# A change to a kernel

A Trainium2 kernel in Tile. Each change is traced through the code before it is run; then its result is given, and at the end why.

## The inputs

From the reference program:

~~~python
kernel_name = 'mk_gnn_resnorm_d2_gnn_r8_920a73'
~~~

The reference program's inputs, by name, type and shape:

~~~text
x: float32 [6250, 160]
src: int32 [200000]
dst: int32 [200000]
edge_attr_10: float32 [200000, 10]
edge_attr_4: float32 [200000, 4]
node_vec1: float32 [6250, 1]
L0_gnn_W1: float32 [64, 64]
L0_gnn_W2: float32 [32, 64]
L0_gnn_W3: float32 [64, 32]
L0_gnn_W4: float32 [32, 32]
L0_gnn_W5: float32 [32, 32]
L0_gnn_Ws: float32 [64, 64]
L0_gnn_Wv: float32 [32, 32]
L1_gnn_W_si0: float32 [64, 64]
L1_gnn_W_si1: float32 [32, 32]
L1_gnn_W_l1_0: float32 [64, 64]
L1_gnn_W_l1_1: float32 [32, 32]
L1_gnn_W_l2_00: float32 [64, 64]
L1_gnn_W_l2_10: float32 [32, 64]
L1_gnn_W_l2_01: float32 [64, 32]
L1_gnn_W_l2_11: float32 [32, 32]
L1_gnn_W_fc1: float32 [10, 100]
L1_gnn_W_fc2: float32 [100, 192]
~~~

## The kernel

This version passes the check below. Parts that the changes do not touch are left out, as marked.

~~~python
import math
from contextlib import ExitStack
import concourse.bass as bass
import concourse.tile as tile
from concourse import bass_isa, mybir
from concourse.bass import ds
from concourse.masks import make_identity
from concourse._compat import with_exitstack
F32 = mybir.dt.float32
BF16 = mybir.dt.bfloat16
I32 = mybir.dt.int32
AF = mybir.ActivationFunctionType
ALU = mybir.AluOpType
AX = mybir.AxisListType
PSUM = bass.MemoryType.PSUM
P = 128
N = 6250
E = 200000
D = 160
M0, M1 = 64, 32
J = 4
CH = P * J
NCH = -(-E // CH)
NB = -(-N // P)
EPS = 1e-5
UNROLL = 4
# ... lines 27 to 30 left out
LIN_S = 1.0 / math.sqrt(M0)
LIN_V = 1.0 / math.sqrt(M1)
FC_SCALE = math.sqrt(2.0) / math.sqrt(10.0) / math.sqrt(100.0)
L2_SCALE = 0.5 / math.sqrt(M0 + M1) / math.sqrt(16.0)
W = 32
NW = N + W + 2
HALF = 312
NWIN = HALF + 2 * (NCH - HALF)
WIDTHS = ((3, 32), (128, 16), (208, 24), (HALF, 32), (NCH, 24))
GRING = 8
PREPARE = 8
LEADS = 67
ROWS = 17
SIZES = (31, 31, 31, 31, 31, 31, 23, 23, 23, 19, 19, 19, 31, 31, 17)
COPIES = 8
LEAD = 3
def expected(node, sign):
    f = math.sqrt(min(1.0, node / N))
    return (E * f + sign * 5.0 * math.sqrt(E * f * (1.0 - f))) / CH
def opening(b):
    return max(0, math.floor(expected(P * b, -1.0)))
def closing(b):
    return min(NCH - 1, math.ceil(expected(P * (b + 1), 1.0)) - 1)
def interleaved():
    units, groups = HALF // 8, list(range(HALF, NCH, 4))
    order = []
    for u in range(units):
        order += range(8 * u, 8 * u + 8)
        while len(groups) > 3 and (17 - (len(groups) - 3) + 1) * units <= (u + 1) * 18:
            order += range(groups[0], min(groups.pop(0) + 4, NCH))
    for g in groups:
        order += range(g, min(g + 4, NCH))
    return order
ORDER = interleaved()
POS = {c: i for i, c in enumerate(ORDER)}
LATE = next(b for b in range(NB) if opening(b) >= HALF)
def closings():
    last = -3
    at = {}
    for i, b in sorted((max(POS[c] for c in range(opening(b), closing(b) + 1)), b) for b in range(NB)):
        last = at[b] = max(i, last + 3)
    return at
CLOSE = closings()
def floor_of(c):
    done = [b for b in range(NB) if CLOSE[b] < POS[c]]
    near = [b for b in done if (b >= LATE) == (c >= HALF)] or [b for b in done if b < LATE]
    return P * (max(near) + 1) if near else 0
def group(c):
    first = 0
    for n in SIZES:
        if c < first + n:
            return first, n
        first += n
def windows(c):
    return (c,) if c < HALF else (HALF + 2 * (c - HALF), HALF + 2 * (c - HALF) + 1)
def width(c):
    return next(w for end, w in WIDTHS if c < end)
@with_exitstack
def gnn_kernel(ctx: ExitStack, tc: tile.TileContext, x, src, dst, ea, sh, avec,
# ... lines 90 to 93 left out
    keep = ctx.enter_context(tc.tile_pool(name="keep", bufs=1))
    rel = keep.tile([P, NCH, J], F32, name="rel")
    srcs = keep.tile([P, NCH, J], I32, name="srcs")
    low = keep.tile([1, NWIN + 1], I32, name="low")
    fits = keep.tile([1, 1], I32, name="fits")
    ident = keep.tile([P, P], F32, name="ident")
    iota = keep.tile([P, W], F32, name="iota")
    early = keep.tile([P, 2, J, D], F32, name="early")
    ahead = {}
    with tc.manual_schedule(), tc.tile_pool(name="ends", bufs=1) as ep:
        dsts = ep.tile([P, NCH, J], I32, name="dsts")
        closed = ep.tile([1, NWIN], F32, name="closed")
        wide = ep.tile([1, NWIN], F32, name="wide")
        def fill(row, chunk, end, value):
            if chunk < end:
                nc.vector.memset(row[:, windows(chunk)[0]:windows(end - 1)[-1] + 1], float(value))
        begin = 0
        for c in range(1, NCH + 1):
            if c == NCH or floor_of(c) != floor_of(begin):
                fill(closed, begin, c, floor_of(begin))
                begin = c
        for (end, w), begin in zip(WIDTHS, (0,) + tuple(e for e, _ in WIDTHS)):
            fill(wide, begin, end, w)
        nc.scalar.dma_start(srcs, src)
        nc.sync.dma_start(dsts, dst)
        nc.gpsimd.iota(iota, pattern=[[1, W]], base=0, channel_multiplier=0,
                       allow_small_or_imprecise_dtypes=True)
        make_identity(nc, ident)
        ahead[0] = gathered(nc, early[:, 0], srcs, x, 0)
        nc.vector.tensor_copy(rel, dsts)
        mm = ep.tile([P, 2, NWIN], F32, name="mm")
# ... lines 125 to 127 left out
        for rows, wins, chunks in parts:
# ... lines 129 to 131 left out
        mx = ep.tile([P, 2, NWIN], F32, name="mx")
        nc.gpsimd.partition_all_reduce(mx.rearrange("p a c -> p (a c)"), mm.rearrange("p a c -> p (a c)"),
                                       P, bass_isa.ReduceOp.max)
        ahead[1] = gathered(nc, early[:, 1], srcs, x, 1)
        nc.vector.memset(low, 0)
        lowf = ep.tile([1, NWIN], F32, name="lowf")
        nc.vector.tensor_scalar(lowf, mx[0:1, 1, :], -1.0, 0.0, op0=ALU.mult, op1=ALU.max)
        nc.vector.tensor_scalar(low[:, 0:NWIN], lowf, float(N), None, op0=ALU.min)
        far = ep.tile([1, 5], F32, name="far")
        span = ep.tile([1, NWIN], F32, name="span")
# ... lines 142 to 146 left out
        nc.vector.tensor_add(closed, closed, mx[0:1, 1, :])
        nc.vector.tensor_reduce(far[:, 4:5], closed, AX.X, ALU.max)
        lim = ep.tile([1, 5], F32, name="lim")
        for i, v in enumerate((0, P * LATE, N + 1, 1, 1)):
            nc.vector.memset(lim[:, i:i + 1], float(v))
        nc.vector.tensor_tensor(far, far, lim, op=ALU.is_lt)
        nc.vector.tensor_reduce(fits, far, AX.X, ALU.min)
        for rows, wins, chunks in parts:
            n = chunks.stop - chunks.start
            nc.vector.tensor_tensor(rel[rows, chunks, :], rel[rows, chunks, :],
                                    mx[rows, 1, wins][:, :, None].to_broadcast([rows.stop - rows.start, n, J]),
                                    op=ALU.add)
    go = nc.values_load(fits[0:1, 0:1], min_val=0, max_val=1,
                        skip_runtime_bounds_check_because="a comparison's result")
    with tc.If(go > 0) as both:
        windowed(tc, x, srcs, rel, low, ident, iota, early, ahead, ea, sh, avec, *weights, out)
    with both.Else():
        general(tc, x, srcs, rel, dst, ea, sh, avec, *weights, out)
def gathered(nc, g, srcs, table, c):
    for j in range(J):
        nc.gpsimd.indirect_dma_start(out=g[:, j, :], out_offset=None, in_=table,
                                     in_offset=bass.IndirectOffsetOnAxis(ap=srcs[:, c, j:j + 1], axis=0))
    return g
@with_exitstack
def windowed(ctx: ExitStack, tc: tile.TileContext, x, srcs, rel, low, ident, iota, early, ahead, ea, sh, avec,
# ... lines 172 to 174 left out
    const = ctx.enter_context(tc.tile_pool(name="const", bufs=1))
    dram = ctx.enter_context(tc.tile_pool(name="dram", bufs=1, space=bass.MemoryType.DRAM))
    ytab = dram.tile([N, D], F32, name="ytab")
    btab = dram.tile([N, D], F32, name="btab")
    etab = dram.tile([ROWS, NCH * CH], F32, name="etab")
    acc = const.tile([P, 5, NW], F32, name="acc")
    bank = ctx.enter_context(tc.tile_pool(name="bank", bufs=1, space=PSUM)).tile([P, 512], F32, name="bank")
    ring = const.tile([P, 3, J, 4, W], F32, name="S")
    eps = const.tile([P, 1], F32, name="eps")
    nc.vector.memset(eps, EPS)
    zero = const.tile([P, 5], F32, name="zero")
    nc.vector.memset(zero, 0.0)
    a_sb = const.tile([P, NB], F32, name="a_sb")
    wb = const.tile([P, 5, D], F32, name="wb")
    wn = const.tile([P, 2 * D], F32, name="wn")
    wn2 = const.tile([M1, 2 * D], F32, name="wn2")
    wc = const.tile([P, 5, D], F32, name="wc")
    fc1 = const.tile([P, 100], F32, name="fc1")
    fc2 = const.tile([100, 192], F32, name="fc2")
    def clear(k):
        nc.scalar.activation(acc[:, k, :], zero[:, 0:1].to_broadcast([P, NW]), AF.Copy)
    def prepare(wp, wpp):
        nc.sync.dma_start(a_sb, avec)
        for w in (wb, wn, wn2, wc):
            nc.vector.memset(w, 0.0)
        for r in range(2):
            nc.sync.dma_start(fc1[64 * r:64 * r + 10, :], wfc1)
        nc.sync.dma_start(fc2, wfc2)
        wss = wp.tile([M0, M0], F32, name="wss")
        nc.sync.dma_start(wss, ws)
        wvs = wp.tile([M1, M1], F32, name="wvs")
        nc.sync.dma_start(wvs, wv)
        def product(name, wt, right, scale):
            k, m = wt.shape
            n = right.shape[1]
            ts = wp.tile([k, m], F32, name=name + "_t")
            nc.sync.dma_start(ts, wt)
            pp = wpp.tile([P, D], F32, name="ph")[:m, :n]
            nc.tensor.matmul(pp, ts, right, start=True, stop=True)
            r = wp.tile([m, n], F32, name=name + "_s")
            nc.scalar.activation(r, pp, AF.Copy, scale=scale)
            return r
        p1 = product("p1", w1t, wss, C0 * LIN_S)
        p2 = product("p2", w2t, wss, C0 * INV3 * LIN_S)
        p3 = product("p3", w3t, wvs, C1 * INV3 * LIN_V)
        p4 = product("p4", w4t, wvs, C1 * INV3 * LIN_V)
        p5 = product("p5", w5t, wvs, C1 * INV6 * LIN_V)
        def put(k, block, half, w, vec, sign=1.0):
            g, r = block, k
            cols = slice(0, M0) if vec is None else slice(M0 + M1 * vec, M0 + M1 * (vec + 1))
            nc.vector.tensor_scalar(wb[32 * r:32 * r + 32, g, cols], w[32 * half:32 * half + 32, :],
                                    sign, None, op0=ALU.mult)
        for half in range(2):
            put(0, half, half, p1, None)
            for i in range(3):
                put(i + 1, half, half, p3, i)
        for i in range(3):
            put(0, 2 + i, 0, p4, i)
            put(i + 1, 2 + i, 0, p2, None)
            put((i + 2) % 3 + 1, 2 + (i + 1) % 3, 0, p5, i)
            put((i + 1) % 3 + 1, 2 + (i + 2) % 3, 0, p5, i, -1.0)
        for o, (w_0, w_1) in enumerate(((wl10, wl11), (wsi0, wsi1))):
            nc.sync.dma_start(wn[0:M0, o * D:o * D + M0], w_0)
            for i in range(2):
# ... lines 239 to 256 left out
    def sums(layer, table, gp, hp):
        with ExitStack() as s:
            wp = s.enter_context(tc.tile_pool(name=f"w{layer}", bufs=2))
            np_ = s.enter_context(tc.tile_pool(name=f"n{layer}", bufs=2))
            if not layer:
                pn = s.enter_context(tc.tile_pool(name="pn", bufs=1, space=PSUM))
                up = s.enter_context(tc.tile_pool(name="up", bufs=1))
            pa = s.enter_context(tc.tile_pool(name=f"pa{layer}", bufs=3 if layer else 4, space=PSUM))
            if layer:
                xp = s.enter_context(tc.tile_pool(name="xp", bufs=1))
                ph_ = s.enter_context(tc.tile_pool(name="ph", bufs=1, space=PSUM))
                pp = s.enter_context(tc.tile_pool(name="pp", bufs=2, space=PSUM))
            s.enter_context(tc.manual_schedule())
            G, S, SH, ET, H, M, PA, AT, RAW = {}, {}, {}, {}, {}, {}, {}, {}, {}
            def load(c):
                if layer or c not in ahead:
                    G[c] = gathered(nc, gp.tile([P, J, D], F32, name="g"), srcs, table, c)
                else:
                    G[c] = ahead.pop(c)
                for first, n in GROUPS:
                    for q in range(4):
                        if POS[c] == fetched[first] + (q if POS[first] >= fetched[first] + 4 else 0):
                            attributes(first, n, q)
            def features(c):
                if c % 4:
                    return
                if POS[c] % 8 >= 4:
                    et = xp.tile([P, 2, CH], F32, name="et")
                else:
                    et = early.rearrange("p a j d -> p (a j d)")
                    et = et[:, :2 * CH].rearrange("p (s e) -> p s e", s=2)
                ET[c // 4] = et
                for i in range(2):
                    if c + 4 <= NCH:
                        nc.sync.dma_start(et[64 * i:64 * i + ROWS, :, :],
                                          etab[:, c * CH:(c + 4) * CH].rearrange("f (s i e) -> f s i e", s=2, i=2)[:, :, i, :])
                    else:
                        for k in range(c + i, NCH, 2):
                            nc.sync.dma_start(et[64 * i:64 * i + ROWS, (k - c) // 2, :], etab[:, k * CH:(k + 1) * CH])
            GROUPS = sorted({group(c) for c in range(NCH)}, key=lambda g: POS[g[0]])
            fetched, last = {}, -2
            for first, n in GROUPS:
                fetched[first] = max(0, POS[first] - 12, last + 2)
                last = POS[first]
            def attributes(first, n, q):
                if not q:
                    RAW[first] = hp.tile([P, 512], F32, name="raw")
                    nc.vector.memset(RAW[first], 0.0)
                nc.sync.dma_start(RAW[first][32 * q:32 * q + n, :],
                                  sh[first:first + n, 32 * q:32 * q + 32, :].rearrange("c p f -> c (p f)"))
            def turn(first):
                sht = SH[first] = hp.tile([P, 16, 32], F32, name="sh1" if first >= HALF else "sh0")
                nc.vector.transpose(sht, RAW.pop(first).rearrange("r (p f) -> r f p", f=16))
            def onehot(c):
                first = group(c)[0]
                if first == c:
                    turn(c)
                w = width(c)
                oh = bank[:, :J * W].rearrange("p (j n) -> p j n", n=W)
                nc.vector.tensor_tensor(oh[:, :, :w], iota[:, None, :w].to_broadcast([P, J, w]),
                                        rel[:, c, :, None].to_broadcast([P, J, w]), op=ALU.is_equal)
                S[c] = ring[:, POS[c] % 3]
                attr = SH[first][:, :, c - first].rearrange("p (j k) -> p j k", j=J)
                nc.vector.tensor_tensor(S[c][:, :, :, :w], oh[:, :, None, :w].to_broadcast([P, J, 4, w]),
                                        attr[:, :, :, None].to_broadcast([P, J, 4, w]), op=ALU.mult)
            def hidden(c):
                if c % 2 == 0:
                    ph = H["p"] = ph_.tile([100, 2, CH], F32, name="ph")
                    for i in range(min(2, NCH - c)):
                        g = 64 * i
                        nc.tensor.matmul(ph[:, i, :], fc1[g:g + 10, :], ET[c // 4][g:g + 10, c % 4 // 2, :],
                                         start=True, stop=True)
                H[c] = wp.tile([100, J, P], F32, name="h")
                nc.scalar.activation(H[c], H["p"][:, c % 2, :].rearrange("f (p j) -> f j p", j=J),
                                     AF.Relu, scale=FC_SCALE)
            def message(c):
                m = M[c] = wp.tile([P, J, 320], F32, name="m")
                h = H.pop(c)
                for q in range(0, J, 2):
                    pw = pp.tile([P, 2, 192], F32, name="pw")
                    for j in range(2):
                        nc.tensor.matmul(pw[:, j, :], h[:, q + j, :], fc2, start=True, stop=True)
                    y = G[c][:, q:q + 2, :]
                    mq = m[:, q:q + 2, :].rearrange("p j (a u) -> p j a u", a=2)
                    nc.vector.tensor_tensor(
                        mq[:, :, :, 0:64], pw[:, :, 0:128].rearrange("p j (a u) -> p j a u", a=2),
                        y[:, :, None, 0:64].to_broadcast([P, 2, 2, 64]), op=ALU.mult)
                    y1 = y[:, :, 64:160].rearrange("p j (d u) -> p j d u", d=3)
                    for a, w in ((0, 128), (1, 160)):
                        nc.vector.tensor_tensor(
                            mq[:, :, a, 64:160].rearrange("p j (d u) -> p j d u", d=3), y1,
                            pw[:, :, None, w:w + 32].to_broadcast([P, 2, 3, 32]), op=ALU.mult)
            def matmuls(c):
                one = S.pop(c)
                t = M.pop(c) if layer else G[c]
                n = t.shape[2]
                h = P // len(windows(c))
                PA[c] = [pa.tile([P, n + D], F32, name="ab") for w in windows(c)]
                for j in range(J):
                    for i, ab in enumerate(PA[c]):
                        nc.tensor.matmul(ab[:, :n], one[h * i:h * i + h, j, :, :], t[h * i:h * i + h, j, :],
                                         start=(j == 0), stop=(j == J - 1), skip_group_check=True)
                del G[c]
            def add(c):
                for w, ab in zip(windows(c), PA.pop(c)):
                    if w % 8 == 0:
                        n = min(8, NWIN - w)
                        _, AT[w // 8] = nc.values_load_multi_w_load_instructions(
                            low[0:1, w:w + n], engines=[mybir.EngineType.DVE], min_val=0, max_val=N,
                            skip_runtime_bounds_check_because="clamped on chip")
                    n = D * (layer + 1)
                    tr = ab[:, n:].rearrange("p (b f) -> p b f", f=W)
                    blocks = ab[:, :n].rearrange("p (l b f) -> p l b f", b=5, f=32)
                    if layer:
                        nc.vector.transpose(tr, blocks[:, 1])
                        nc.vector.transpose(tr[0:32], blocks[0:32, 0])
                    else:
                        nc.vector.transpose(tr, blocks[:, 0])
                    v = acc[:, :, ds(AT[w // 8][w % 8], width(c))]
                    nc.vector.tensor_tensor(v, v, tr[:, :, :width(c)], op=ALU.add)
            T = {}
            def rows(b):
                return min(P, N - b * P)
            def sent_rows(engine, b, to, from_):
                cut = LEADS if CLOSE[b] < NCH - 8 and rows(b) == P else rows(b)
                for part in (slice(0, cut), slice(cut, rows(b))):
                    if part.start < part.stop:
                        engine.dma_start(to[part], from_[part])
            def projected(name, pool, weights, b):
                r = rows(b)
                po = T[name, b] = pool.tile([P, D], F32, name=name)
                for g in range(5):
                    lhs = acc[:, g, b * P:b * P + r]
                    nc.tensor.matmul(po[:r], lhs, weights[:, g, :], start=(g == 0), stop=(g == 4))
            def deviation(b):
                r = rows(b)
                sd = T["sd", b] = np_.tile([P, 1], F32, name="sd")
                nc.scalar.activation(sd[:r], T["mv", b][:r, 1:2], AF.Sqrt, bias=eps[:r])
            def moments(b, z):
                r = rows(b)
                stats = np_.tile([P, 6], F32, name="stats")
                nc.vector.bn_stats(stats[:r], z[:r])
                mv = T["mv", b] = np_.tile([P, 2], F32, name="mv")
                nc.vector.bn_aggr(mv[:r], stats[:r])
            def normed(name, b):
                r = rows(b)
                rs = np_.tile([P, 1], F32, name="rs")
                nc.vector.reciprocal(rs[:r], T.pop(("sd", b))[:r])
                o = T[name, b] = T.pop(("z", b))
                nc.vector.tensor_scalar(o[:r], o[:r], T.pop(("mv", b))[:r, 0:1], rs[:r],
                                        op0=ALU.subtract, op1=ALU.mult)
            def rows_of(name, table, b):
                t = T[name, b] = np_.tile([P, D], F32, name=name)
                sent_rows(nc.sync, b, t, table[b * P:b * P + rows(b), :])
            def fetch(b):
                rows_of("xt", x, b)
            def project(b):
                projected("ph", pn, wb, b)
            def rectify(b):
                r = rows(b)
                rl = T["rl", b] = np_.tile([P, D], F32, name="rl")
                nc.scalar.activation(rl[:r], T.pop(("ph", b))[:r], AF.Relu)
                nc.scalar.activation(acc[:, :, b * P:b * P + r], zero[:, :, None].to_broadcast([P, 5, r]), AF.Copy)
            def residual(b):
                r = rows(b)
                z = T["z", b] = np_.tile([P, D], F32, name="z")
                nc.vector.scalar_tensor_tensor(z[:r], T.pop(("xt", b))[:r], 2.0, T.pop(("rl", b))[:r],
                                               op0=ALU.mult, op1=ALU.add)
                moments(b, z)
            def turned(b):
                r = rows(b)
                x1 = T["x1", b]
                xp = T["xp", b] = pn.tile([P, 2, P], F32, name="xp")
                nc.tensor.transpose(xp[:, 0, :r], x1[:r, 0:P], ident[:r, :r])
                nc.tensor.transpose(xp[:M1, 1, :r], x1[:r, P:D], ident[:r, :r])
            def kept(b):
                r = rows(b)
                xp = T.pop(("xp", b))
                xT = T["xT", b] = np_.tile([P, 2, P], F32, name="xT")
                nc.scalar.activation(xT[:, 0, :r], xp[:, 0, :r], AF.Copy)
                nc.scalar.activation(xT[:M1, 1, :r], xp[:M1, 1, :r], AF.Copy)
            def linear(b):
                r = rows(b)
                xT = T.pop(("xT", b))
                pl = T["pl", b] = pn.tile([P, 2 * D], F32, name="pl")
                nc.tensor.matmul(pl[:r], xT[:, 0, :r], wn, start=True, stop=False)
                nc.tensor.matmul(pl[:r], xT[:M1, 1, :r], wn2, start=False, stop=True)
            def written(b):
                r = rows(b)
                pl = T.pop(("pl", b))
                y = np_.tile([P, D], F32, name="y")
                nc.scalar.activation(y[:r], pl[:r, 0:D], AF.Copy, scale=a_sb[:r, b:b + 1])
                sent_rows(nc.scalar, b, ytab[b * P:b * P + r, :], y)
                base = np_.tile([P, D], F32, name="base")
                nc.vector.scalar_tensor_tensor(base[:r], pl[:r, D:2 * D], a_sb[:r, b:b + 1], T.pop(("x1", b))[:r],
                                               op0=ALU.mult, op1=ALU.add)
                sent_rows(nc.sync, b, btab[b * P:b * P + r, :], base)
            def fetch_base(b):
                rows_of("base", btab, b)
            def project_last(b):
                r = rows(b)
                po = T["po", b] = bank[:, J * W:J * W + D]
                for g in range(5):
                    lhs = acc[:, g, b * P:b * P + r]
                    nc.tensor.matmul(po[:r], lhs, wc[:, g, :], start=(g == 0), stop=(g == 4))
            def residual_last(b):
                r = rows(b)
                z = T["z", b] = np_.tile([P, D], F32, name="z")
                nc.vector.scalar_tensor_tensor(z[:r], T.pop(("po", b))[:r], a_sb[:r, b:b + 1],
                                               T.pop(("base", b))[:r], op0=ALU.mult, op1=ALU.add)
                moments(b, z)
            def sent(b):
                normed("o", b)
                sent_rows(nc.sync, b, out[b * P:b * P + rows(b), :], T.pop(("o", b)))
            if layer:
                stages = [(load, 0), (features, -LEAD), (onehot, 1), (hidden, 1), (add, 4), (message, 2), (matmuls, 3)]
                parts = [(fetch_base, 3), (project_last, 5), (residual_last, 6), (deviation, 7), (sent, 8)]
            else:
                stages = [(load, 0), (onehot, 1), (add, 3), (matmuls, 2)]
                parts = [(fetch, 4), (project, 6), (rectify, 7), (residual, 8), (deviation, 9),
                         (lambda b: normed("x1", b), 10), (turned, 11), (kept, 12), (linear, 13), (written, 14)]
            for t in range(max(CLOSE.values()) + 16):
                if layer and not t:
                    features(ORDER[0])
                for f, lag in stages:
                    if 0 <= t - lag < NCH:
                        f(ORDER[t - lag])
                for f, lag in reversed(parts):
                    for b in range(NB):
                        if CLOSE[b] == t - lag:
                            f(b)
                if not layer:
                    for k in range(2 * t, min(2 * t + 2, 5)):
                        clear(k)
                if not layer and t >= 2 * PREPARE and t % 32 == 0 and t // 32 <= COPIES:
                    part = slice((t // 32 - 1) * (NCH * CH // COPIES), t // 32 * (NCH * CH // COPIES))
                    nc.sync.dma_start(etab[0:10, part], ea[:, part])
                    nc.sync.dma_start(etab[10:ROWS, part], ea[0:ROWS - 10, part])
                if not layer and t == PREPARE:
                    prepare(up, pn)
    with tc.tile_pool(name="g", bufs=GRING) as gp, tc.tile_pool(name="sh", bufs=1) as hp:
        sums(0, x, gp, hp)
        sums(1, ytab, gp, hp)
@with_exitstack
def general(ctx: ExitStack, tc: tile.TileContext, x, srcs, rel, dst, ea, sh, avec,
# ... lines 502 to 504 left out
    const = ctx.enter_context(tc.tile_pool(name="any_const", bufs=1))
    dram = ctx.enter_context(tc.tile_pool(name="any_dram", bufs=1, space=bass.MemoryType.DRAM))
    ytab = dram.tile([N, D], F32, name="ytab")
    dsts = rel.bitcast(I32)
    nc.sync.dma_start(dsts, dst)
    a_sb = const.tile([P, NB], F32, name="a_sb")
    nc.sync.dma_start(a_sb, avec)
    ident = const.tile([P, P], F32, name="ident")
    make_identity(nc, ident)
    iota = const.tile([P, P], F32, name="iota")
    nc.gpsimd.iota(iota, pattern=[[1, P]], base=0, channel_multiplier=0,
                   allow_small_or_imprecise_dtypes=True)
    blk = const.tile([P, NB], F32, name="blk")
    nc.gpsimd.iota(blk, pattern=[[P, NB]], base=0, channel_multiplier=0,
                   allow_small_or_imprecise_dtypes=True)
    zl = const.tile([P, P], BF16, name="zl")
    nc.vector.memset(zl, 0.0)
    zr = const.tile([P, 512], BF16, name="zr")
    nc.vector.memset(zr, 0.0)
    eps = const.tile([P, 1], F32, name="eps")
    nc.vector.memset(eps, EPS)
    bnd = const.tile([1, 2, NB], I32, name="bnd")
    with tc.tile_pool(name="any_rng", bufs=1) as rp, tc.tile_pool(name="any_rngp", bufs=1, space=PSUM) as rpp:
        dstf = rp.tile([P, NCH, J], F32, name="dstf")
        nc.vector.tensor_copy(dstf, dsts)
        mm = rp.tile([P, 2, NCH], F32, name="mm")
        nc.vector.tensor_reduce(mm[:, 0, :], dstf, AX.X, ALU.max)
        nc.vector.tensor_reduce(mm[:, 1, :], dstf, AX.X, ALU.min)
        nc.vector.tensor_scalar(mm[:, 1, :], mm[:, 1, :], -1.0, None, op0=ALU.mult)
        mx = rp.tile([P, 2, NCH], F32, name="mx")
        nc.gpsimd.partition_all_reduce(mx.rearrange("p a c -> p (a c)"), mm.rearrange("p a c -> p (a c)"),
                                       P, bass_isa.ReduceOp.max)
        ends = rp.tile([P, 2], F32, name="ends")
# ... lines 538 to 540 left out
        cs = rp.tile([P, 2, NCH], F32, name="cs")
# ... lines 542 to 544 left out
        t = rp.tile([P, NCH], F32, name="t")
        nc.vector.tensor_scalar(t, mx[:, 1, :], ends[:, 1:2], None, op0=ALU.is_gt)
        touch = rp.tile([P, NCH], F32, name="touch")
        nc.vector.scalar_tensor_tensor(touch, mx[:, 0, :], ends[:, 0:1], t, op0=ALU.is_ge, op1=ALU.mult)
        nc.vector.tensor_mul(cs, cs, touch[:, None, :].to_broadcast([P, 2, NCH]))
        far = rp.tile([P, 2], F32, name="far")
        nc.vector.tensor_reduce(far, cs, AX.X, ALU.max)
        st = rp.tile([P, 2], F32, name="st")
# ... lines 553 to 556 left out
        for i in range(2):
            pt = rpp.tile([1, P], F32, name="pt")
            nc.tensor.transpose(pt, st[:, i:i + 1], ident)
            nc.vector.tensor_copy(bnd[:, i, :], pt[:, :NB])
    wb = const.tile([P, 5, D], F32, name="wb")
    nc.vector.memset(wb, 0.0)
    wn = const.tile([P, 2 * D], F32, name="wn")
    nc.vector.memset(wn, 0.0)
    wn2 = const.tile([M1, 2 * D], F32, name="wn2")
    nc.vector.memset(wn2, 0.0)
    wc = const.tile([P, 4, D], F32, name="wc")
    nc.vector.memset(wc, 0.0)
    fc1 = const.tile([10, 100], F32, name="fc1")
    nc.scalar.dma_start(fc1, wfc1)
    fc2 = const.tile([100, 192], F32, name="fc2")
    nc.scalar.dma_start(fc2, wfc2)
    with tc.tile_pool(name="any_wp", bufs=1) as wp, tc.tile_pool(name="any_wpp", bufs=2, space=PSUM) as wpp:
        wss = wp.tile([M0, M0], F32, name="wss")
        nc.sync.dma_start(wss, ws)
        wvs = wp.tile([M1, M1], F32, name="wvs")
        nc.sync.dma_start(wvs, wv)
        def product(name, wt, right, scale):
            k, m = wt.shape
            n = right.shape[1]
            ts = wp.tile([k, m], F32, name=name + "_t")
            nc.sync.dma_start(ts, wt)
            pp = wpp.tile([m, n], F32, name="pp")
            nc.tensor.matmul(pp, ts, right, start=True, stop=True)
            r = wp.tile([m, n], F32, name=name + "_s")
            nc.scalar.activation(r, pp, AF.Copy, scale=scale)
            return r
# ... lines 588 to 591 left out
        p5 = product("p5", w5t, wvs, C1 * INV6 * LIN_V)
        def put(k, block, half, w, vec, sign=1.0):
            g, r = divmod(5 * k + block, 4)
            cols = slice(0, M0) if vec is None else slice(M0 + M1 * vec, M0 + M1 * (vec + 1))
            nc.vector.tensor_scalar(wb[32 * r:32 * r + 32, g, cols], w[32 * half:32 * half + 32, :],
                                    sign, None, op0=ALU.mult)
        for half in range(2):
# ... lines 599 to 614 left out
        nc.vector.tensor_scalar(wn2, wn2, LIN_V, None, op0=ALU.mult)
        def place(block, half, w, vec):
            g, r = divmod(block, 4)
            cols = slice(0, M0) if vec is None else slice(M0 + M1 * vec, M0 + M1 * (vec + 1))
            nc.scalar.dma_start(wc[32 * r:32 * r + 32, g, cols], w[32 * half:32 * half + 32, :])
        for half in range(2):
# ... lines 621 to 633 left out
    base = const.tile([P, NB, D], F32, name="base")
    def sums(layer, table, acc):
        width = acc.shape[2]
        banks = -(-width // 512)
        with ExitStack() as s:
            pipe_pool = s.enter_context(tc.tile_pool(name=f"any_pipe{layer}", bufs=1))
            work = s.enter_context(tc.tile_pool(name=f"any_work{layer}", bufs=3))
            ps_acc = s.enter_context(tc.tile_pool(name=f"any_psa{layer}", bufs=1, space=PSUM))
            ps_w = s.enter_context(tc.tile_pool(name=f"any_psw{layer}", bufs=2, space=PSUM)) if layer else None
            with tc.For_i(0, NB, 1) as b:
# ... lines 644 to 647 left out
                ids = work.tile([P, P], F32, name="ids", bufs=1)
                first = work.tile([P, 1], F32, name="first", bufs=1)
                nc.vector.tensor_copy(first, blk[:, ds(b, 1)])
                nc.vector.tensor_scalar(ids, iota, first, None, op0=ALU.add)
                ps = ps_acc.tile([P, banks, 512], F32, name="ps")
                for k in range(banks):
                    nc.tensor.matmul(ps[:, k, :], zl, zr, start=True, stop=False, skip_group_check=True)
                def chunk(i):
                    return nc.s_assert_within(lo + i, 0, NCH - 1,
                                              skip_runtime_bounds_check_because="lo + n is at most NCH")
                def load(pipe, i):
                    c = chunk(i)
                    idx = pipe.intermediate_tile([P, J], I32, name="idx")
                    nc.gpsimd.tensor_copy(idx, srcs[:, ds(c, 1), :].rearrange("p a j -> p (a j)"))
                    g = [pipe.intermediate_tile([P, D], F32, name=f"g{j}") for j in range(J)]
                    for j in range(J):
                        nc.gpsimd.indirect_dma_start(
                            out=g[j], out_offset=None, in_=table,
                            in_offset=bass.IndirectOffsetOnAxis(ap=idx[:, j:j + 1], axis=0))
                    s4 = pipe.intermediate_tile([P, J, 4], F32, name="s4")
                    nc.sync.dma_start(s4.rearrange("p j k -> p (j k)"),
                                      sh[ds(c, 1), :, :].rearrange("c p f -> p (c f)"))
                    r = (idx, s4, *g)
                    if layer:
                        et = pipe.intermediate_tile([10, CH], F32, name="et")
                        nc.sync.dma_start(et, ea[:, ds(c * CH, CH)])
                        r = (et,) + r
                    return r
                def compute(pipe, i, r):
# ... lines 677 to 680 left out
                    df = work.tile([P, J], F32, name="df")
                    nc.vector.tensor_copy(df, dsts[:, ds(c, 1), :].rearrange("p a j -> p (a j)"))
                    if layer:
                        ph = ps_w.tile([100, CH], F32, name="ph")
                        nc.tensor.matmul(ph, fc1, et, start=True, stop=True)
                        h = work.tile([100, CH], F32, name="h", bufs=2)
                        nc.scalar.activation(h, ph, AF.Relu, scale=FC_SCALE)
                        hv = h.rearrange("f (p j) -> f j p", j=J)
                    for j in range(J):
                        oh = work.tile([P, P], F32, name="oh")
                        nc.vector.tensor_scalar(oh, ids, df[:, j:j + 1], None, op0=ALU.is_equal)
                        os = work.tile([P, 4, P], F32, name="os")
# ... lines 693 to 696 left out
                        if layer:
                            pw = ps_w.tile([P, 192], F32, name="pw")
# ... lines 699 to 719 left out
    def messages(pw, y, work):
        m = work.tile([P, 384], F32, name="m")
        blocks = m[:, 160:384].rearrange("p (a f) -> p a f", f=32)
        y1 = y[:, M0:].rearrange("p (d u) -> p d u", d=3)
        nc.vector.tensor_mul(m[:, 0:64], pw[:, 0:64], y[:, 0:64])
        nc.vector.tensor_mul(m[:, 64:160].rearrange("p (d u) -> p d u", d=3), y1,
                             pw[:, None, 128:160].to_broadcast([P, 3, 32]))
        nc.vector.tensor_mul(blocks[:, 2:5:2, :], pw[:, 64:128].rearrange("p (a f) -> p a f", a=2),
                             y[:, 0:64].rearrange("p (a f) -> p a f", a=2))
        nc.vector.tensor_mul(blocks[:, 0:7:3, :], y1, pw[:, None, 160:192].to_broadcast([P, 3, 32]))
        return m
    def norm(o, z, rows, pool):
        stats = pool.tile([P, 6], F32, name="stats")
        nc.vector.bn_stats(stats[:rows], z)
        mv = pool.tile([P, 2], F32, name="mv")
        nc.vector.bn_aggr(mv[:rows], stats[:rows])
        sd = pool.tile([P, 1], F32, name="sd")
        nc.scalar.activation(sd[:rows], mv[:rows, 1:2], AF.Sqrt, bias=eps[:rows])
        rs = pool.tile([P, 1], F32, name="rs")
        nc.vector.reciprocal(rs[:rows], sd[:rows])
        nc.vector.tensor_scalar(o, z, mv[:rows, 0:1], rs[:rows], op0=ALU.subtract, op1=ALU.mult)
    with tc.tile_pool(name="any_acc0p", bufs=1) as ap0:
        acc = ap0.tile([P, NB, 4 * D], F32, name="acc0")
        sums(0, x, acc)
        with tc.tile_pool(name="any_n0", bufs=3) as np_, tc.tile_pool(name="any_n0t", bufs=1, space=PSUM) as pt, \
                tc.tile_pool(name="any_n0m", bufs=2, space=PSUM) as pm:
            for b in range(NB):
                r = min(P, N - b * P)
                xt = np_.tile([P, D], F32, name="xt")
                nc.sync.dma_start(xt[:r], x[b * P:b * P + r, :])
                tp = pt.tile([P, 5, P], F32, name="tp")
                for g in range(5):
                    nc.tensor.transpose(tp[:, g, :], acc[:, b, g * P:(g + 1) * P], ident)
                at = np_.tile([P, 5, P], F32, name="at")
                nc.vector.tensor_copy(at[:, 0:2, :], tp[:, 0:2, :])
                nc.scalar.activation(at[:, 2:5, :], tp[:, 2:5, :], AF.Copy)
                ph = pm.tile([P, D], F32, name="ph")
                for g in range(5):
                    nc.tensor.matmul(ph, at[:, g, :], wb[:, g, :], start=(g == 0), stop=(g == 4))
                rl = np_.tile([P, D], F32, name="rl")
                nc.scalar.activation(rl, ph, AF.Relu)
                z = np_.tile([P, D], F32, name="z")
                nc.vector.scalar_tensor_tensor(z[:r], xt[:r], 2.0, rl[:r], op0=ALU.mult, op1=ALU.add)
                x1 = np_.tile([P, D], F32, name="x1")
                norm(x1[:r], z[:r], r, np_)
                xp = pt.tile([P, 2, P], F32, name="xp")
                nc.tensor.transpose(xp[:, 0, :r], x1[:r, 0:P], ident[:r, :r])
                nc.tensor.transpose(xp[:M1, 1, :r], x1[:r, P:D], ident[:r, :r])
                xT = np_.tile([P, 2, P], F32, name="xT")
                nc.scalar.activation(xT[:, 0, :r], xp[:, 0, :r], AF.Copy)
                nc.vector.tensor_copy(xT[:M1, 1, :r], xp[:M1, 1, :r])
                pl = pm.tile([P, 2 * D], F32, name="pl")
                nc.tensor.matmul(pl[:r], xT[:, 0, :r], wn, start=True, stop=False)
                nc.tensor.matmul(pl[:r], xT[:M1, 1, :r], wn2, start=False, stop=True)
                y = np_.tile([P, D], F32, name="y")
# ... lines 775 to 778 left out
    with tc.tile_pool(name="any_acc1p", bufs=1) as ap1:
        acc = ap1.tile([P, NB, 448], F32, name="acc1")
        sums(1, ytab, acc)
        with tc.tile_pool(name="any_n1", bufs=3) as np_, tc.tile_pool(name="any_n1t", bufs=2, space=PSUM) as pt, \
                tc.tile_pool(name="any_n1m", bufs=2, space=PSUM) as pm:
            for b in range(NB):
                r = min(P, N - b * P)
                tp = pt.tile([P, 4, P], F32, name="tp")
                at = np_.tile([P, 4, P], F32, name="at")
# ... lines 788 to 793 left out
                po = pm.tile([P, D], F32, name="po")
# ... lines 795 to 797 left out
                z = np_.tile([P, D], F32, name="z")
                nc.vector.scalar_tensor_tensor(z[:r], po[:r], a_sb[:r, b:b + 1], base[:r, b, :],
                                               op0=ALU.mult, op1=ALU.add)
                o = np_.tile([P, D], F32, name="o")
                norm(o[:r], z[:r], r, np_)
                nc.sync.dma_start(out[b * P:b * P + r, :], o[:r])
def kernel(**inputs):
# ... lines 805 to 809 left out
    def by_component(v):
        return np.concatenate([v[:, :M0], v[:, M0:].reshape(N, M1, 3).transpose(0, 2, 1).reshape(N, 3 * M1)], 1)
    def padded(v, rows, value=0):
        return np.concatenate([v, np.full((rows - v.shape[0],) + v.shape[1:], value, v.dtype)], 0)
    def ends(v, value):
        return padded(v, ep, value).reshape(NCH, P, J).transpose(1, 0, 2)
# ... lines 816 to 832 left out
    args = [nc.dram_tensor(f"in_{k}", v.shape, mybir.dt.from_np(v.dtype), kind="ExternalInput").ap()
            for k, v in arrays.items()]
    args.append(nc.dram_tensor("out_0", (N, D), F32, kind="ExternalOutput").ap())
# ... lines 836 to 841 left out
~~~

## The check

Each version is built for the chip and then run in the instruction-level simulator with its race detector on. The run must end, and the outputs must be finite and agree with the reference within bounds. A version can fail by a data race, a semaphore race, a deadlock, NaN or inf, wrong values, a read of memory that it has not written, or a refusal by the build. The simulator fills memory that was never written with NaN and refuses most reads of bytes that still belong to an earlier tile. Tile gives a tile its slot at its first write; tiles of one tag take their slots in the order in which the code first writes them, while other ready work may be reordered; a deadlock over slots is found when the kernel is built.

## Change 1, to the kernel above

~~~diff
--- before.py
+++ after.py
@@ -36,12 +36,12 @@
 NW = N + W + 2
 HALF = 312
 NWIN = HALF + 2 * (NCH - HALF)
-WIDTHS = ((3, 32), (128, 16), (208, 24), (HALF, 32), (NCH, 24))
+WIDTHS = ((4, 32), (128, 16), (208, 24), (HALF, 32), (NCH, 24))
 GRING = 8
 PREPARE = 8
-LEADS = 67
+LEADS = 94
 ROWS = 17
-SIZES = (31, 31, 31, 31, 31, 31, 23, 23, 23, 19, 19, 19, 31, 31, 17)
+STEP = 30
 COPIES = 8
 LEAD = 3
 def expected(node, sign):
@@ -76,11 +76,9 @@
     near = [b for b in done if (b >= LATE) == (c >= HALF)] or [b for b in done if b < LATE]
     return P * (max(near) + 1) if near else 0
 def group(c):
-    first = 0
-    for n in SIZES:
-        if c < first + n:
-            return first, n
-        first += n
+    begin, end = (0, HALF) if c < HALF else (HALF, NCH)
+    first = c - (c - begin) % STEP
+    return first, 31 if end - first >= STEP else next(n for n in (17, 19, 23, 29, 31) if n >= end - first)
 def windows(c):
     return (c,) if c < HALF else (HALF + 2 * (c - HALF), HALF + 2 * (c - HALF) + 1)
 def width(c):
@@ -179,7 +177,7 @@
     etab = dram.tile([ROWS, NCH * CH], F32, name="etab")
     acc = const.tile([P, 5, NW], F32, name="acc")
     bank = ctx.enter_context(tc.tile_pool(name="bank", bufs=1, space=PSUM)).tile([P, 512], F32, name="bank")
-    ring = const.tile([P, 3, J, 4, W], F32, name="S")
+    ring = const.tile([P, 2, 2, J, 4, W], F32, name="S")
     eps = const.tile([P, 1], F32, name="eps")
     nc.vector.memset(eps, EPS)
     zero = const.tile([P, 5], F32, name="zero")
@@ -261,18 +259,20 @@
             if not layer:
                 pn = s.enter_context(tc.tile_pool(name="pn", bufs=1, space=PSUM))
                 up = s.enter_context(tc.tile_pool(name="up", bufs=1))
-            pa = s.enter_context(tc.tile_pool(name=f"pa{layer}", bufs=3 if layer else 4, space=PSUM))
+            pa = s.enter_context(tc.tile_pool(name=f"pa{layer}", bufs=3 if layer else 2, space=PSUM))
             if layer:
                 xp = s.enter_context(tc.tile_pool(name="xp", bufs=1))
                 ph_ = s.enter_context(tc.tile_pool(name="ph", bufs=1, space=PSUM))
-                pp = s.enter_context(tc.tile_pool(name="pp", bufs=2, space=PSUM))
+                pp = s.enter_context(tc.tile_pool(name="pp", bufs=1, space=PSUM))
             s.enter_context(tc.manual_schedule())
-            G, S, SH, ET, H, M, PA, AT, RAW = {}, {}, {}, {}, {}, {}, {}, {}, {}
+            G, S, SH, ET, H, M, PA, AT, RAW, GP = {}, {}, {}, {}, {}, {}, {}, {}, {}, {}
             def load(c):
+                i, half = divmod(POS[c], 2)
+                if not half:
+                    GP[i] = early if not layer and c in ahead else gp.tile([P, 2, J, D], F32, name="g")
+                G[c] = GP[i][:, half]
                 if layer or c not in ahead:
-                    G[c] = gathered(nc, gp.tile([P, J, D], F32, name="g"), srcs, table, c)
-                else:
-                    G[c] = ahead.pop(c)
+                    gathered(nc, G[c], srcs, table, c)
                 for first, n in GROUPS:
                     for q in range(4):
                         if POS[c] == fetched[first] + (q if POS[first] >= fetched[first] + 4 else 0):
@@ -305,20 +305,27 @@
                 nc.sync.dma_start(RAW[first][32 * q:32 * q + n, :],
                                   sh[first:first + n, 32 * q:32 * q + 32, :].rearrange("c p f -> c (p f)"))
             def turn(first):
-                sht = SH[first] = hp.tile([P, 16, 32], F32, name="sh1" if first >= HALF else "sh0")
-                nc.vector.transpose(sht, RAW.pop(first).rearrange("r (p f) -> r f p", f=16))
+                sht = SH[first] = hp.tile([P, 32, 16], F32, name="sh1" if first >= HALF else "sh0")
+                nc.vector.transpose(sht.rearrange("p c f -> p f c"), RAW.pop(first).rearrange("r (p f) -> r f p", f=16))
             def onehot(c):
+                if POS[c] % 2:
+                    return
+                n = min(2, NCH - c)
                 first = group(c)[0]
                 if first == c:
                     turn(c)
                 w = width(c)
-                oh = bank[:, :J * W].rearrange("p (j n) -> p j n", n=W)
-                nc.vector.tensor_tensor(oh[:, :, :w], iota[:, None, :w].to_broadcast([P, J, w]),
-                                        rel[:, c, :, None].to_broadcast([P, J, w]), op=ALU.is_equal)
-                S[c] = ring[:, POS[c] % 3]
-                attr = SH[first][:, :, c - first].rearrange("p (j k) -> p j k", j=J)
-                nc.vector.tensor_tensor(S[c][:, :, :, :w], oh[:, :, None, :w].to_broadcast([P, J, 4, w]),
-                                        attr[:, :, :, None].to_broadcast([P, J, 4, w]), op=ALU.mult)
+                oh = bank[:, :n * J * W].rearrange("p (j n) -> p j n", n=W)
+                nc.vector.tensor_tensor(oh[:, :, :w], iota[:, None, :w].to_broadcast([P, n * J, w]),
+                                        rel[:, c:c + n, :].rearrange("p c j -> p (c j)")[:, :, None].to_broadcast([P, n * J, w]),
+                                        op=ALU.is_equal)
+                pair = ring[:, POS[c] // 2 % 2]
+                for i in range(n):
+                    S[c + i] = pair[:, i]
+                attr = SH[first][:, c - first:c - first + n, :].rearrange("p c (j k) -> p (c j) k", k=4)
+                nc.vector.tensor_tensor(pair.rearrange("p c j k n -> p (c j) k n")[:, :n * J, :, :w],
+                                        oh[:, :, None, :w].to_broadcast([P, n * J, 4, w]),
+                                        attr[:, :, :, None].to_broadcast([P, n * J, 4, w]), op=ALU.mult)
             def hidden(c):
                 if c % 2 == 0:
                     ph = H["p"] = ph_.tile([100, 2, CH], F32, name="ph")
@@ -332,46 +339,66 @@
             def message(c):
                 m = M[c] = wp.tile([P, J, 320], F32, name="m")
                 h = H.pop(c)
-                for q in range(0, J, 2):
-                    pw = pp.tile([P, 2, 192], F32, name="pw")
-                    for j in range(2):
-                        nc.tensor.matmul(pw[:, j, :], h[:, q + j, :], fc2, start=True, stop=True)
-                    y = G[c][:, q:q + 2, :]
-                    mq = m[:, q:q + 2, :].rearrange("p j (a u) -> p j a u", a=2)
+                pw = pp.tile([P, J, 256], F32, name="pw")
+                for j in range(J):
+                    nc.tensor.matmul(pw[:, j, 0:192], h[:, j, :], fc2, start=True, stop=True)
+                y = G[c]
+                mq = m.rearrange("p j (a u) -> p j a u", a=2)
+                nc.vector.tensor_tensor(
+                    mq[:, :, :, 0:64], pw[:, :, 0:128].rearrange("p j (a u) -> p j a u", a=2),
+                    y[:, :, None, 0:64].to_broadcast([P, J, 2, 64]), op=ALU.mult)
+                y1 = y[:, :, 64:160].rearrange("p j (d u) -> p j d u", d=3)
+                for a, w in ((0, 128), (1, 160)):
                     nc.vector.tensor_tensor(
-                        mq[:, :, :, 0:64], pw[:, :, 0:128].rearrange("p j (a u) -> p j a u", a=2),
-                        y[:, :, None, 0:64].to_broadcast([P, 2, 2, 64]), op=ALU.mult)
-                    y1 = y[:, :, 64:160].rearrange("p j (d u) -> p j d u", d=3)
-                    for a, w in ((0, 128), (1, 160)):
-                        nc.vector.tensor_tensor(
-                            mq[:, :, a, 64:160].rearrange("p j (d u) -> p j d u", d=3), y1,
-                            pw[:, :, None, w:w + 32].to_broadcast([P, 2, 3, 32]), op=ALU.mult)
+                        mq[:, :, a, 64:160].rearrange("p j (d u) -> p j d u", d=3), y1,
+                        pw[:, :, None, w:w + 32].to_broadcast([P, J, 3, 32]), op=ALU.mult)
+            def unit(c):
+                if layer or c >= HALF:
+                    return [c]
+                return [c - 1, c] if POS[c] % 2 else []
             def matmuls(c):
-                one = S.pop(c)
-                t = M.pop(c) if layer else G[c]
-                n = t.shape[2]
+                chunks = unit(c)
+                if not chunks:
+                    return
+                n = D * (layer + 1)
                 h = P // len(windows(c))
-                PA[c] = [pa.tile([P, n + D], F32, name="ab") for w in windows(c)]
-                for j in range(J):
-                    for i, ab in enumerate(PA[c]):
-                        nc.tensor.matmul(ab[:, :n], one[h * i:h * i + h, j, :, :], t[h * i:h * i + h, j, :],
-                                         start=(j == 0), stop=(j == J - 1), skip_group_check=True)
-                del G[c]
+                if layer:
+                    PA[c] = [pa.tile([P, n + D], F32, name="ab") for w in windows(c)]
+                else:
+                    both = PA["unit", c] = pa.tile([P, 2, 512], F32, name="ab")
+                    PA[c] = [both[:, i, :n + D] for i in range(2)]
+                    rows = GP[POS[c] // 2][:, :, :, 0:1] if len(chunks) > 1 else G[c][:, None, :, 0:1]
+                    nc.tensor.matmul(both[:, 0, n + D:n + D + J * len(chunks)], S[chunks[0]][:, 0, :, :],
+                                     rows.rearrange("p a j o -> p (a j o)"), start=True, stop=True, skip_group_check=True)
+                for j in range(J * len(chunks)):
+                    k = chunks[j // J]
+                    t = M[k] if layer else G[k]
+                    for i, ab in enumerate(PA[c] if len(chunks) == 1 else [PA[c][j // J]]):
+                        nc.tensor.matmul(ab[:, :n], S[k][h * i:h * i + h, j % J, :, :], t[h * i:h * i + h, j % J, :],
+                                         start=(j % J == 0), stop=(j % J == J - 1), skip_group_check=True)
+                for k in chunks:
+                    del G[k], S[k]
+                    M.pop(k, None)
             def add(c):
-                for w, ab in zip(windows(c), PA.pop(c)):
+                chunks = unit(c)
+                if not chunks:
+                    return
+                wins = [w for k in chunks for w in windows(k)]
+                if not layer:
+                    both = PA.pop(("unit", c))
+                    nc.vector.transpose(both[:, :, D:2 * D], both[:, :, 0:D])
+                for w, ab in zip(wins, PA.pop(c)):
                     if w % 8 == 0:
                         n = min(8, NWIN - w)
                         _, AT[w // 8] = nc.values_load_multi_w_load_instructions(
                             low[0:1, w:w + n], engines=[mybir.EngineType.DVE], min_val=0, max_val=N,
                             skip_runtime_bounds_check_because="clamped on chip")
                     n = D * (layer + 1)
-                    tr = ab[:, n:].rearrange("p (b f) -> p b f", f=W)
-                    blocks = ab[:, :n].rearrange("p (l b f) -> p l b f", b=5, f=32)
+                    tr = ab[:, n:n + D].rearrange("p (b f) -> p b f", f=W)
                     if layer:
+                        blocks = ab[:, :n].rearrange("p (l b f) -> p l b f", b=5, f=32)
                         nc.vector.transpose(tr, blocks[:, 1])
                         nc.vector.transpose(tr[0:32], blocks[0:32, 0])
-                    else:
-                        nc.vector.transpose(tr, blocks[:, 0])
                     v = acc[:, :, ds(AT[w // 8][w % 8], width(c))]
                     nc.vector.tensor_tensor(v, v, tr[:, :, :width(c)], op=ALU.add)
             T = {}
@@ -455,7 +482,7 @@
                 rows_of("base", btab, b)
             def project_last(b):
                 r = rows(b)
-                po = T["po", b] = bank[:, J * W:J * W + D]
+                po = T["po", b] = bank[:, 2 * J * W:2 * J * W + D]
                 for g in range(5):
                     lhs = acc[:, g, b * P:b * P + r]
                     nc.tensor.matmul(po[:r], lhs, wc[:, g, :], start=(g == 0), stop=(g == 4))
@@ -469,7 +496,7 @@
                 normed("o", b)
                 sent_rows(nc.sync, b, out[b * P:b * P + rows(b), :], T.pop(("o", b)))
             if layer:
-                stages = [(load, 0), (features, -LEAD), (onehot, 1), (hidden, 1), (add, 4), (message, 2), (matmuls, 3)]
+                stages = [(load, 0), (features, -LEAD), (onehot, 2), (hidden, 1), (add, 4), (message, 2), (matmuls, 3)]
                 parts = [(fetch_base, 3), (project_last, 5), (residual_last, 6), (deviation, 7), (sent, 8)]
             else:
                 stages = [(load, 0), (onehot, 1), (add, 3), (matmuls, 2)]
@@ -494,7 +521,7 @@
                     nc.sync.dma_start(etab[10:ROWS, part], ea[0:ROWS - 10, part])
                 if not layer and t == PREPARE:
                     prepare(up, pn)
-    with tc.tile_pool(name="g", bufs=GRING) as gp, tc.tile_pool(name="sh", bufs=1) as hp:
+    with tc.tile_pool(name="g", bufs=GRING // 2) as gp, tc.tile_pool(name="sh", bufs=1) as hp:
         sums(0, x, gp, hp)
         sums(1, ytab, gp, hp)
 @with_exitstack
~~~

### Trace

1. The diff in order:
 - WIDTHS moves its first edge from 3 to 4, and LEADS from 67 to 94. SIZES gives way to STEP=30 with a new `group`.
 - `ring` becomes [P,2,2,J,4,W], two pairs of chunks. Layer 0's `pa` goes to 2 bufs, and `pp` to 1 buf.
 - `load` fills half of a pair tile `g`, or `early`. `turn` stores `sht` as [P,32,16].
 - `onehot` works on pairs, with `oh` in up to 256 columns of `bank`.
 - `message` takes all J at once in pw [P,4,256].
 - `matmuls` and `add` run by `unit`, with a [P,2,512] `ab` in layer 0 and one extra small matmul.
 - `project_last` moves to column 256. Layer 1's `onehot` lag goes from 1 to 2. Pool `g` has GRING // 2 = 4 bufs.

2. Constants: NCH = 391, HALF = 312, NWIN = 470. ORDER has 39 units of 8 with groups of 4 between them. The k-th group (k = 1..17) follows unit count ceil(39k/18): 3, 5, 7, 9, 11, 13, 16, 18, 20, 22, 24, 26, 29, 31, 33, 35, 37. The groups at 380, 384 and 388 come last. Every block starts at an even chunk and an even position, so a pair (c, c+1) is adjacent in POS. Chunk 390 is alone, and `min(2, NCH - c)` gives 1.

3. Does a pair cross an attribute group? STEP is even, and 0 and 312 are even, so it does not. The sizes are 31, except first = 300 (12 left, so 17 rows, 300..316) and first = 372 (19 left, so 19 rows, up to 390). No row of `sh` past 390 is read. Group 342 reads 342..372. In bounds.

4. Stale ring columns: matmuls read all W columns, but `onehot` writes only `:w`. The pairs at positions 0 and 2 are chunks 0..3, all of width 32 under the new `(4, 32)`, and they fill both pair slots. This closes the NaN question, and explains the edit.

5. PSUM banks. Layer 0: `bank` 1, `pn` with ph, xp, pl 3, `pa` 2 × 2 = 4, total 8. Layer 1: `bank` 1, `pa` 3 × 1 (480 fp32 fits 512), `ph` 2, `pp` 4·256·4 = 4096 B = 2, total 8. Each pw[:, j, 0:192] sits at column 0 or 256 of a bank and stays within it. The SBUF ring grows by 2 KiB per partition. The full total is not formed here.

6. The extra matmul writes both[:, 0, 320:328] from S[chunks[0]] and 4 or 8 feature columns. Both are written: S by `onehot` one or two trips earlier, `rows` by the gathers. It starts and stops before the real groups. By the Trainium skill's PSUM page a start flag clears bits over its bank, not data, and the next group begins with its own start. No open group is harmed, and columns 320..327 are not read.
 Within one bank the real groups run one after another too: for a pair, j = 0..3 in bank 0, then 4..7 in bank 1; for a late chunk the two windows alternate but lie in separate banks.

7. `add` in layer 0: an in-bank transpose from columns 0..159 to 160..319 of both halves, then two accumulates. For a pair, `wins` = [c-1, c]; for a late chunk, its two windows. `w % 8 == 0` still reaches every AT load before use. The even chunk's sum moves from its position + 3 to + 4, while `project` is at CLOSE + 6. Closed.

8. Ring reuse. Layer 0: pair i is written at t = 2i+1 and read at 2i+3 for a pair (2i+2 and 2i+3 for late chunks). Its slot is rewritten at 2i+5. Layer 1: written at 2i+2, read at 2i+3 and 2i+4, rewritten at 2i+6. Dependencies point backwards in both. `bank` columns 0..255 and 256..415 are disjoint, and both uses are tracked on one tile.

9. The lag change moves `turn`. RAW has one slot: `hp` has bufs=1 and name="raw". Its first write is the Vector memset in `attributes`, called from `load` (lag 0). Its last read is `nc.vector.transpose(... RAW.pop(first) ...)` in `turn`, called from `onehot`. Guard: `fetched[first] = max(0, POS[first] - 12, last + 2)`. Can the next RAW be written before the old one is turned?
 - Layer 0, lag 1: turn at last + 1, next memset no earlier than last + 2. Safe.
 - Layer 1, lag 2: turn at last + 2, and the next memset may fall at last + 2 as well. `stages` lists `(load, 0)` before `(onehot, 2)`, so the memset is emitted first whenever the guard binds.

10. Does it bind? That needs successive group starts fewer than 14 positions apart. Positions of firsts:
 - 0 at 0. 312 at 8·3 = 24. Chunk 30 is in unit 3 with one late group before it, so 34. 60 at 72, 90 at 110, 120 at 144.
 - 342 is the third chunk of the 8th group: 8·18 + 28 + 2 = 174. 150 at 150 + 32 = 182.
 - Later, 270 at 330, and 372 at 8·35 + 60 = 340.
 For first = 30: max(0, 34 - 12, 24 + 2) = 26. The guard binds. It binds again at 182 (176 = 174 + 2) and at 340 (332 = 330 + 2).

11. Layer 1, trip t = 26, by hand. `load(ORDER[26])`: POS = 26 = fetched[30], and 34 ≥ 30 so q = 0 is due now. `attributes(30, 31, 0)` makes a new `raw` and emits `nc.vector.memset(RAW[30], 0.0)`. Later in the same trip `onehot(ORDER[24])` is chunk 312, where `first == c`, and `turn(312)` emits the transpose of RAW[312]. The two RAW entries have different keys but one slot.

12. Could the order be mended by the scheduler? The loop is inside `tc.manual_schedule()`, so emitted order stands on the Vector queue, which the Trainium skill's PSUM page calls strict FIFO. The memset needs the slot, the slot is freed only after every accessor of RAW[312], and one of these, the transpose, stands behind the memset on the same queue. Neither can go. In the old code the same trip had lag 1, so the transpose fell at t = 25.

13. Remaining places. `early` for `et` in layer 1 follows its last layer 0 use. `g` with 4 pair slots: layer 1 last reads pair i in `message` at 2i+3, and the slot is reused at 2i+8. sh0 and sh1 are rewritten only when the following group of their half starts. `H`, `M` and `PA` keep their lags. LEADS only moves a row cut. Parts of `sums` and `prepare` are left out and do not touch this.

14. Weighing: the space and operand checks show no refusal, and layer 0 traces clean. The certain fault is the cycle over the single `raw` slot at t = 26 of layer 1, which would be found while slots are given at build time, before any value is computed. The forecast is a deadlock.

Verdict before the run: it deadlocks (chance of passing: 4 in 100).

### Result

The version deadlocked.

~~~text
DeadlockException: Deadlock detected!
Tile raw_12697 (needed by I-12698, InstMemset from kernel.py::304) is waiting for a slot of tag 'raw' (without tag= or offset=, a tile's tag is its name) of pool 'sh' (bufs=1); all of that tag's slots are held by raw_12171.
Tile g_12947 (needed by I-12950, InstDMACopy from kernel.py::165) is waiting for a slot of tag 'g' (without tag= or offset=, a tile's tag is its name) of pool 'g' (bufs=4); all of that tag's slots are held by g_12613, g_12684, g_12763, g_12868.
Tile pw_12745 (needed by I-12746, InstMatmult from kernel.py::344) is waiting for a slot of tag 'pw' (without tag= or offset=, a tile's tag is its name) of pool 'pp' (bufs=1); all of that tag's slots are held by pw_12710.
Tile h_12779 (needed by I-12780, InstActivation from kernel.py::337) is waiting for a slot of tag 'h' (without tag= or offset=, a tile's tag is its name) of pool 'w1' (bufs=2); all of that tag's slots are held by h_12704, h_12739.
If the tiles on a line above must be live at the same time, raise bufs= for their tag or give some of them another tag.
  line 863, in kernel: with tile.TileContext(nc) as tc:
~~~

## Trying a fix

Steps 9 to 12 found this fault: raw_12697 is RAW[30], whose memset I-12698 precedes the transpose that frees raw_12171, RAW[312]. The g, pw and h lines follow from it. `last + 2` assumes lag 1; the repair tried here reserves one more trip while keeping the new lag 2.

~~~diff
--- before.py
+++ after.py
@@ -295,7 +295,7 @@
                             nc.sync.dma_start(et[64 * i:64 * i + ROWS, (k - c) // 2, :], etab[:, k * CH:(k + 1) * CH])
             GROUPS = sorted({group(c) for c in range(NCH)}, key=lambda g: POS[g[0]])
-            fetched, last = {}, -2
+            fetched, last = {}, -3
             for first, n in GROUPS:
-                fetched[first] = max(0, POS[first] - 12, last + 2)
+                fetched[first] = max(0, POS[first] - 12, last + 3)
                 last = POS[first]
             def attributes(first, n, q):
~~~

The turn of a group falls at `last + 2` at the latest, and the next memset now at `last + 3` or later: trips 27, 177 and 333 for the three bound groups. Their starts, 34, 182 and 340, leave room for all four pieces. Starting `last` at -3 keeps the first fetch at 0. No memory is added. The remaining risk is a race or value fault that the deadlock hid, chiefly in the paired PSUM work. Chance of passing: 82 in 100.

The patched version passed the check.

The run confirms that one more trip of spacing ends the deadlock and that no second fault hid behind it in the check; the patched version was not run on a chip. The patch cures the fault. It also moves layer 0's bound fetches one trip later, which lag 1 there did not need, so it gives up a trip of prefetch. `last + 2 + layer` would confine the spacing to layer 1, but was not run.

## Why change 1 failed

The deciding rule comes from the code and the message: when the last read of the old tile and the first write of the new one use one slot and stand on one queue in emitted order, the read has to be emitted first. Here both are on the Vector queue, and the refill emitted first waits for a read queued behind it. Before the change, lag 1 put the transpose one trip ahead of the earliest fetch that the guard allowed.

On a chip. The build stops while the instructions are being ordered, so no program exists and nothing reaches a chip.

The trace in hindsight. The forecast was right. Steps 9 to 12 decided it, by comparing the guard with the new lag of `onehot` and then running one trip by hand. Their positions and binding fetches recount. The result settles the doubt in step 12, whether scheduling could mend the order. Step 13 is wrong that parts of `sums` are left out: the `sums` of `windowed`, which the change edits, is printed whole. The patched version alters the fetch guard and its initial value and nothing else, and it passed, which supports the closures on banks, ring columns and slot reuse, as far as the simulator checks them.

To carry over. When a change gives a stage more lag in a manually scheduled loop, recompute every guard that spaces a refill of a single-slot tile after that stage's last read. Check the order of emission within the trip where the two meet.
